# Raw-Bass fused GNN aggregation plus top-2 mixture-of-experts kernel, five engines synchronised by hand-counted semaphores

A Trainium2 kernel in raw Bass, reviewed for correctness before it was run.

## The reference

~~~python
import numpy as np
import jax
import jax.numpy as jnp
def _softmax(x, axis=-1):
    return jax.nn.softmax(x, axis=axis)
def _gelu(x):
    return jax.nn.gelu(x, approximate=True)
def _silu(x):
    return jax.nn.silu(x)
def _sigmoid(x):
    return jax.nn.sigmoid(x)
def _layernorm(x, axis=-1, eps=1e-05):
    m = jnp.mean(x, axis=axis, keepdims=True)
    v = jnp.var(x, axis=axis, keepdims=True)
    return (x - m) / jnp.sqrt(v + eps)
def _scatter_add(tgt, idx, src, axis=0):
    return tgt.at[idx].add(src)
def _segment_sum(src, seg, n):
    return jax.ops.segment_sum(src, seg, n)
kernel_name = 'mk_adj_ffn_d1_adj_r2_e9e28b'
def setup_inputs(seed: int=0):
    np.random.seed(seed)
    _w = jnp.asarray
    def _rec_inputs():
        import jax
        import jax.numpy as jnp
        _gk = jax.random.key(seed)
        x = -0.0002928 + 1 * jax.random.normal(jax.random.fold_in(_gk, 1), (4096, 128), jnp.float32)
        _a = jax.random.bernoulli(jax.random.fold_in(_gk, 2), 0.000976562, (4096, 4096))
        _a = jnp.logical_or(_a, jnp.swapaxes(_a, -1, -2))
        _a = jnp.logical_or(_a, jnp.eye(4096, dtype=bool))
        adj = _a.astype(jnp.int32)
        return (x, adj)
    x, adj = _rec_inputs()
    def _L0_gnn_setup():
        import jax, jax.numpy as jnp
        import numpy as np
        N = 8192
        F_IN = 128
        F_OUT = 128
        key = jax.random.key(seed)
        k1, k2, k3 = jax.random.split(key, 3)
        x = jax.random.normal(k1, (N, F_IN), dtype=jnp.float32)
        adj = jax.random.randint(k2, (N, N), 0, 2, dtype=jnp.int32)
        stdv = np.sqrt(6.0 / (2 * F_IN + F_OUT)).astype(np.float32)
        weight = jax.random.uniform(k3, (2 * F_IN, F_OUT), dtype=jnp.float32, minval=-stdv, maxval=stdv)
        bias = jnp.zeros((F_OUT,), dtype=jnp.float32)
        return {'x': x, 'adj': adj, 'weight': weight, 'bias': bias}
    _L0_gnn_all = _L0_gnn_setup()
    _L0_gnn_in = {k: v for k, v in _L0_gnn_all.items() if k in ('weight', 'bias')}
    del _L0_gnn_all
    def _L0_ffn_setup():
        import math
        import jax, jax.numpy as jnp
        import numpy as np
        CAPACITY_FACTOR = 1.25
        TOP_K = 2
        LN_EPS = 1e-05
        def _layer_norm(x, gamma, beta):
            mu = jnp.mean(x, axis=-1, keepdims=True)
            var = jnp.var(x, axis=-1, keepdims=True)
            return (x - mu) * jax.lax.rsqrt(var + LN_EPS) * gamma + beta
        key = jax.random.key(seed)
        ks = jax.random.split(key, 4)
        B, S, D, F, E = (8, 2048, 128, 256, 8)
        x = jax.random.normal(ks[0], (B, S, D), dtype=jnp.float32)
        Wr = jax.random.normal(ks[1], (D, E), dtype=jnp.float32) / np.sqrt(D)
        br = jnp.zeros((E,), jnp.float32)
        W1 = jax.random.normal(ks[2], (E, D, F), dtype=jnp.float32) / np.sqrt(D)
        b1 = jnp.zeros((E, F), jnp.float32)
        W2 = jax.random.normal(ks[3], (E, F, D), dtype=jnp.float32) / np.sqrt(F)
        b2 = jnp.zeros((E, D), jnp.float32)
        gamma = jnp.ones((D,), jnp.float32)
        beta = jnp.zeros((D,), jnp.float32)
        return {'x': x, 'Wr': Wr, 'br': br, 'W1': W1, 'b1': b1, 'W2': W2, 'b2': b2, 'gamma': gamma, 'beta': beta}
    _L0_ffn_all = _L0_ffn_setup()
    _L0_ffn_in = {k: v for k, v in _L0_ffn_all.items() if k in ('Wr', 'br', 'W1', 'b1', 'W2', 'b2', 'gamma', 'beta')}
    del _L0_ffn_all
    return {'x': x, 'adj': adj, 'L0_gnn_weight': _L0_gnn_in['weight'], 'L0_gnn_bias': _L0_gnn_in['bias'], 'L0_ffn_Wr': _L0_ffn_in['Wr'], 'L0_ffn_br': _L0_ffn_in['br'], 'L0_ffn_W1': _L0_ffn_in['W1'], 'L0_ffn_b1': _L0_ffn_in['b1'], 'L0_ffn_W2': _L0_ffn_in['W2'], 'L0_ffn_b2': _L0_ffn_in['b2'], 'L0_ffn_gamma': _L0_ffn_in['gamma'], 'L0_ffn_beta': _L0_ffn_in['beta']}
def reference(x, adj, L0_gnn_weight, L0_gnn_bias, L0_ffn_Wr, L0_ffn_br, L0_ffn_W1, L0_ffn_b1, L0_ffn_W2, L0_ffn_b2, L0_ffn_gamma, L0_ffn_beta):
    import jax
    import jax.numpy as jnp
    def _L0_gnn_ref(x, adj, weight, bias):
        import jax, jax.numpy as jnp
        import numpy as np
        N = 8192
        F_IN = 128
        F_OUT = 128
        a = adj.astype(x.dtype)
        deg = jnp.sum(a, axis=1, keepdims=True)
        x1 = a @ x / deg
        n_x = jnp.concatenate([x1, x], axis=1)
        return n_x @ weight + bias
    def _L0_ffn_ref(x, Wr, br, W1, b1, W2, b2, gamma, beta):
        import math
        import jax, jax.numpy as jnp
        import numpy as np
        CAPACITY_FACTOR = 1.25
        TOP_K = 2
        LN_EPS = 1e-05
        def _layer_norm(x, gamma, beta):
            mu = jnp.mean(x, axis=-1, keepdims=True)
            var = jnp.var(x, axis=-1, keepdims=True)
            return (x - mu) * jax.lax.rsqrt(var + LN_EPS) * gamma + beta
        B, S, D = x.shape
        E = Wr.shape[1]
        N = B * S
        K = TOP_K
        logits = jnp.mean(x, axis=1) @ Wr + br
        routing_weights = jax.nn.softmax(logits, axis=-1)
        capacity = float(math.ceil(N * CAPACITY_FACTOR / E))
        expected_loads = routing_weights.sum(axis=0) * (N / B)
        scale = jnp.where(expected_loads > capacity, capacity / expected_loads, 1.0)
        routing_weights = jax.nn.softmax(routing_weights * scale, axis=-1)
        rw_tok = jnp.broadcast_to(routing_weights[:, None, :], (B, S, E)).reshape(N, E)
        top_w, top_i = jax.lax.top_k(rw_tok, K)
        top_w = jax.nn.softmax(top_w, axis=-1)
        xf = x.reshape(N, D)
        h = jax.nn.gelu(jnp.einsum('nd,edf->enf', xf, W1) + b1[:, None, :], approximate=False)
        y = jnp.einsum('enf,efd->end', h, W2) + b2[:, None, :]
        w_dense = jnp.zeros((N, E), x.dtype).at[jnp.arange(N)[:, None], top_i].add(top_w)
        out = jnp.einsum('ne,end->nd', w_dense, y).reshape(B, S, D)
        out = _layer_norm(out + x, gamma, beta)
        return out
    x = x + _L0_gnn_ref(_layernorm(x, axis=-1), adj, L0_gnn_weight, L0_gnn_bias)
    x = x + _L0_ffn_ref(_layernorm(x, axis=-1)[None], L0_ffn_Wr, L0_ffn_br, L0_ffn_W1, L0_ffn_b1, L0_ffn_W2, L0_ffn_b2, L0_ffn_gamma, L0_ffn_beta)[0]
    return x
_drawn_inputs = setup_inputs
def setup_inputs(seed=0):
    import zlib
    import numpy as np
    out = dict(_drawn_inputs(seed))
    spreads = {'L0_gnn_bias': (0.0, 0.1),
     'L0_ffn_br': (0.0, 0.8),
     'L0_ffn_b1': (0.0, 0.426),
     'L0_ffn_b2': (0.0, 0.323),
     'L0_ffn_gamma': (1.0, 0.2),
     'L0_ffn_beta': (0.0, 0.1)}
    factors = {'L0_ffn_Wr': 8.0}
    for name, (base, spread) in spreads.items():
        noise = np.random.default_rng([zlib.crc32(name.encode()), seed]).standard_normal(out[name].shape)
        drawn = base * np.exp(spread * noise) if base else spread * noise
        out[name] = jnp.asarray(drawn.astype(out[name].dtype))
    for name, factor in factors.items():
        out[name] = (out[name] * factor).astype(out[name].dtype)
    return out
~~~

## The kernel

A first version; none has passed the check yet.

The kernel runs the whole layer on one core. It streams the int32 adjacency in 16 double-buffered row blocks, casts to fp16 pairs, turns 32×32 blocks on the Vector engine and aggregates a high/low fp16 split of the scaled, normalised features. Residual, second layernorm and transposes are software-pipelined behind the aggregation, and degrees come from the cast's accumulator output. It then computes the single batch-wide routing decision and gathers only the two chosen experts. The dense FFN, final layernorm and store run over eight double-buffered chunks, reusing the adjacency buffers as scratch.

~~~python
import math
from contextlib import ExitStack
import concourse.bass as bass
from concourse import mybir
from concourse.alu_op_type import AluOpType as ALU
F32 = mybir.dt.float32
F16 = mybir.dt.float16
I32 = mybir.dt.int32
U32 = mybir.dt.uint32
ACT = mybir.ActivationFunctionType
AX = mybir.AxisListType
def gnn_moe_kernel(nc, x, adj, gnn_weight, gnn_bias, Wr, br, W1, b1, W2, b2, gamma, beta, out):
    P = 128
    Q, L = 4, 32
    N, D = x.shape
    E, _, F = W1.shape
    T = N // P
    QS = N // Q
    NB = T // 2
    BR = QS // NB
    SPLIT = 4096.0
    EPS = 1e-5
    CAPACITY = float(math.ceil(N * 1.25 / E))
    TOPK = 2
    NC = F // P
    HC = TOPK * NC
    TC = 4
    NF = T // TC
    FW = TC * P
    PEEL = 4
    with ExitStack() as ctx:
        def sb(name, shape, dt=F32):
            return ctx.enter_context(nc.sbuf_tensor(name, shape, dt))
        def sem(name):
            return ctx.enter_context(nc.semaphore(name))
        adj_raw = [sb(f"adj_raw{s}", [P, Q, 2, QS], I32) for s in range(2)]
        adj_pair = sb("adj_pair", [P, Q, QS, 2], F16)
        adj_t = [sb(f"adj_t{s}", [P, Q, L, 2 * L], F16) for s in range(2)]
        deg_part = [sb(f"deg_part{s}", [P, Q, 2]) for s in range(2)]
        deg_spread = [sb(f"deg_spread{s}", [P, 2, Q, L // 2, 2]) for s in range(2)]
        xs_parts = sb("xs_parts", [P, T, 2, D], F16)
        x_res = sb("x_res", [P, T, D])
        xs = sb("xs", [P, T, D])
        xn_t = sb("xn_t", [P, T * P])
        w1_all = sb("w1_all", [P, E * F])
        b1_rows = sb("b1_rows", [E * NC, P])
        b1_all = sb("b1_all", [P, E * NC])
        wg = sb("wg", [P, 2, D])
        bg_row = sb("bg_row", [1, D])
        wr = sb("wr", [P, E])
        br_all = sb("br_all", [P, E])
        gamma_all = sb("gamma_all", [P, D])
        beta_all = sb("beta_all", [P, D])
        ident = sb("ident", [P, P])
        lane_mask = sb("lane_mask", [P, L])
        split_const = sb("split_const", [P, P])
        neg_half = sb("neg_half", [P, T])
        bn6 = sb("bn6", [P, T, 6])
        mv1 = sb("mv1", [P, T, 2])
        rstd1 = sb("rstd1", [P, T])
        bn6b = sb("bn6b", [P, 2, 6])
        xs_stage = [sb(f"xs_stage{s}", [P, 2, D]) for s in range(2)]
        x2_stage = [sb(f"x2_stage{s}", [P, 2, D]) for s in range(2)]
        xn_stage = [sb(f"xn_stage{s}", [P, 2, D]) for s in range(2)]
        mv2 = [sb(f"mv2_{s}", [P, 2, 2]) for s in range(2)]
        var2 = sb("var2", [P, 2])
        rstd2 = [sb(f"rstd2_{s}", [P, 2]) for s in range(2)]
        rdeg = sb("rdeg", [P, 2])
        agg_sb = sb("agg_sb", [P, 2 * P])
        xs_t = sb("xs_t", [P, 2 * P])
        col_sum = sb("col_sum", [P, NB])
        route = sb("route", [P, 24, E])
        top_idx = sb("top_idx", [P, 8], U32)
        b1_sel = sb("b1_sel", [P, TOPK, NC])
        b2_sel = sb("b2_sel", [P, D])
        free2 = adj_pair[:, :, :, :].rearrange("p k s e -> p (k s e)").bitcast(F32)
        w1_sel = free2[:, 0:TOPK * F]
        w2_sel = free2[:, TOPK * F:TOPK * F + HC * D].rearrange("p (k d) -> p k d", k=HC)
        free = adj_raw[0][:, :, :, :].rearrange("p k e s -> p (k e s)").bitcast(F32)
        hid = [[free[:, (s * HC + k) * FW:(s * HC + k + 1) * FW] for k in range(HC)] for s in range(2)]
        w2_all = free[:, 2 * HC * FW:2 * HC * FW + E * NC * D].rearrange("p (k d) -> p k d", k=E * NC)
        b2_all = free[:, 2 * HC * FW + E * NC * D:2 * HC * FW + E * NC * D + E * D]
        free1 = adj_raw[1][:, :, :, :].rearrange("p k e s -> p (k e s)").bitcast(F32)
        def slots(n):
            return [free1[:, (n + s) * FW:(n + s + 1) * FW].rearrange("p (t d) -> p t d", t=TC) for s in range(2)]
        skip, ysum, centred, result = slots(0), slots(2), slots(4), slots(6)
        bn6c = [sb(f"bn6c{s}", [P, TC, 6]) for s in range(2)]
        mv3 = [sb(f"mv3_{s}", [P, TC, 2]) for s in range(2)]
        var3 = [sb(f"var3_{s}", [P, TC]) for s in range(2)]
        rstd3 = [sb(f"rstd3_{s}", [P, TC]) for s in range(2)]
        bank = [ctx.enter_context(nc.psum_tensor(f"bank{i}", [P, 512], F32)) for i in range(8)]
        p_agg = [bank[0], bank[1]]
        p_xst, p_xnt, p_nb, p_self, p_deg = bank[2], bank[3], bank[4], bank[5], bank[6]
        p_logit = bank[7]
        x_in = sem("x_in")
        weights_in = sem("weights_in")
        late_in = sem("late_in")
        self_staged = sem("self_staged")
        xn2_kept = sem("xn2_kept")
        adj_in = [[sem(f"adj_in{s}_{k}") for k in range(Q)] for s in range(2)]
        consts_done = sem("consts_done")
        pool_step = sem("pool_step")
        bn1_done = sem("bn1_done")
        stats1_done = sem("stats1_done")
        rstd1_done = sem("rstd1_done")
        norm1_done = sem("norm1_done")
        high_done = sem("high_done")
        low_done = sem("low_done")
        cast_done = sem("cast_done")
        turned = sem("turned")
        spread_done = sem("spread_done")
        agg_done = sem("agg_done")
        xst_done = sem("xst_done")
        agg_copied = sem("agg_copied")
        proj_done = sem("proj_done")
        self_added = sem("self_added")
        x2_done = sem("x2_done")
        bn2_done = sem("bn2_done")
        stats2_done = sem("stats2_done")
        var2_done = sem("var2_done")
        rstd2_done = sem("rstd2_done")
        norm2_done = sem("norm2_done")
        xnt_done = sem("xnt_done")
        xnt_copied = sem("xnt_copied")
        beta_added = sem("beta_added")
        chain = sem("chain")
        wr_scaled = sem("wr_scaled")
        b1_turned = sem("b1_turned")
        logits_done = sem("logits_done")
        exp_asked = sem("exp_asked")
        exp_done = sem("exp_done")
        sel_done = sem("sel_done")
        hid_mm_done = sem("hid_mm_done")
        gelu_done = sem("gelu_done")
        y_mm_done = sem("y_mm_done")
        skip_done = sem("skip_done")
        ysum_done = sem("ysum_done")
        bn3_done = sem("bn3_done")
        stats3_done = sem("stats3_done")
        var3_done = sem("var3_done")
        rstd3_done = sem("rstd3_done")
        centred_done = sem("centred_done")
        result_done = sem("result_done")
        stored = sem("stored")
        x_q = x.rearrange("(q b a) f -> q a b f", q=Q, b=T, a=L)
        out_q = out.rearrange("(q b a) f -> q a b f", q=Q, b=T, a=L)
        adj_v = adj.rearrange("(k n c e) (q s) -> n k q c e s", k=Q, n=NB, c=L, e=2, q=Q)
        block = ctx.enter_context(nc.Block())
        def live(b):
            return not isinstance(b, int) or 0 <= b < NB
        def load_adj(eng, b, s, quadrants):
            for k in range(Q):
                for q in quadrants:
                    eng.dma_start(adj_raw[s][32 * q:32 * q + 32, k, :, :], adj_v[b, k, q]).then_inc(adj_in[s][k], 16)
        @block.sync
        def _(sp):
            for q in range(Q):
                sp.dma_start(x_res[32 * q:32 * q + 32, :, :], x_q[q]).then_inc(x_in, 16)
            for s in range(2):
                load_adj(sp, s, s, (0, 1))
            with sp.Fori(2, NB - 1, 2) as b0:
                for s in range(2):
                    b = b0 + s
                    sp.wait_ge(cast_done, 8 * b - 8)
                    load_adj(sp, b, s, (0, 1))
            for f in range(NF):
                sp.wait_ge(result_done, TC * (f + 1))
                for q in range(Q):
                    sp.dma_start(out_q[q][:, TC * f:TC * f + TC, :], result[f % 2][32 * q:32 * q + 32, :, :])\
                      .then_inc(stored, 16)
            sp.wait_ge(stored, 16 * Q * NF)
        @block.scalar
        def _(act):
            for s in range(2):
                load_adj(act, s, s, (2, 3))
            for g in range(4):
                act.wait_ge(norm1_done, 8 * (g + 1))
                act.activation(xs_parts[:, 8 * g:8 * g + 8, 0, :], xs[:, 8 * g:8 * g + 8, :], ACT.Copy)\
                   .then_inc(high_done, 1)
            def step(g, s):
                if live(g):
                    if not isinstance(g, int) or g >= 2:
                        act.wait_ge(spread_done, 2 * g - 2)
                    for k in range(Q):
                        act.wait_ge(adj_in[s][k], 32 * (g - s) + 64)
                        if not isinstance(g, int) or g >= 1:
                            act.wait_ge(turned, 4 * g - 3 + k)
                        for e in range(2):
                            act.activation(adj_pair[:, k, :, e], adj_raw[s][:, k, e, :], ACT.Copy,
                                           accum_out=deg_part[s][:, k, e:e + 1]).then_inc(cast_done, 1)
                if live(g - 3):
                    b = g - 3
                    act.wait_ge(xnt_done, b + 1)
                    act.activation(xn_t[:, bass.ds(b * 2 * P, 2 * P)], p_xnt[:, 0:2 * P], ACT.Copy,
                                   accum_out=col_sum[:, bass.ds(b, 1)]).then_inc(xnt_copied, 1)
                if live(g - 1):
                    b = g - 1
                    if not isinstance(b, int) or b >= 1:
                        act.wait_ge(proj_done, b)
                    act.wait_ge(agg_done, b + 1)
                    act.activation(agg_sb[:, :].rearrange("p (h k a) -> p k h a", h=2, k=Q),
                                   p_agg[1 - s][:, 0:2 * P].rearrange("p (k h a) -> p k h a", k=Q, h=2), ACT.Copy)\
                       .then_inc(agg_copied, 1)
                    act.wait_ge(xst_done, b + 1)
                    act.activation(xs_t[:, :], p_xst[:, 0:2 * P], ACT.Copy).then_inc(agg_copied, 1)
            def refill(g, s):
                act.wait_ge(cast_done, 8 * g + 8)
                load_adj(act, g + 2, s, (2, 3))
            for g in range(PEEL):
                step(g, g % 2)
                refill(g, g % 2)
            with act.Fori(PEEL, NB - 3, 2) as g0:
                for s in range(2):
                    step(g0 + s, s)
                    refill(g0 + s, s)
            for g in range(NB - 2, NB + 3):
                step(g, g % 2)
            act.wait_ge(exp_asked, 1)
            act.activation(route[:, 2, :], route[:, 0, :], ACT.Exp, bias=route[:, 1, 0:1],
                           accum_out=route[:, 3, 0:1]).then_inc(exp_done, 1)
            act.wait_ge(exp_asked, 2)
            act.activation(route[:, 10, :], route[:, 8, :], ACT.Exp, bias=route[:, 9, 0:1],
                           accum_out=route[:, 11, 0:1]).then_inc(exp_done, 1)
            act.wait_ge(exp_asked, 3)
            act.activation(route[:, 15, 0:TOPK], route[:, 13, 0:TOPK], ACT.Exp, bias=route[:, 14, 0:1],
                           accum_out=route[:, 16, 0:1]).then_inc(exp_done, 1)
            act.wait_ge(sel_done, 1)
            def gelus(f, s):
                for k in range(HC):
                    act.wait_ge(hid_mm_done, HC * f + k + 1)
                    if k == 0 and (not isinstance(f, int) or f >= 2):
                        act.wait_ge(y_mm_done, TC * f - TC)
                    act.activation(hid[s][k], bank[k][:, :], ACT.Gelu, bias=b1_sel[:, k // NC, k % NC:k % NC + 1])\
                       .then_inc(gelu_done, 1)
            gelus(0, 0)
            gelus(1, 1)
            with act.Fori(2, NF - 1, 2) as f0:
                gelus(f0, 0)
                gelus(f0 + 1, 1)
        @block.gpsimd
        def _(pool):
            for dst, src in (
                    (wg[:, :, :], gnn_weight.rearrange("(h f) o -> f h o", h=2)),
                    (bg_row[0:1, :], gnn_bias.unsqueeze(0)),
                    (wr[:, :], Wr),
                    (br_all[:, :], br.partition_broadcast(P)),
                    (gamma_all[:, :], gamma.partition_broadcast(P)),
                    (beta_all[:, :], beta.partition_broadcast(P)),
                    (w1_all[:, :].rearrange("d (e f) -> d e f", e=E), W1.rearrange("e d f -> d e f")),
                    (b1_rows[:, :], b1.rearrange("e (c f) -> (e c) f", c=NC))):
                pool.dma_start(dst, src).then_inc(weights_in, 16)
            pool.memset(ident[:, :], 0.0).then_inc(pool_step, 1)
            pool.memset(neg_half[:, :], -0.5).then_inc(pool_step, 1)
            pool.memset(split_const[:, :], SPLIT).then_inc(consts_done, 1)
            pool.wait_ge(pool_step, 2)
            pool.affine_select(out=ident[:, :], in_=ident[:, :], compare_op=ALU.not_equal, fill=1.0, base=0,
                               pattern=[[-1, P]], channel_multiplier=1).then_inc(consts_done, 1)
            pool.wait_ge(consts_done, 2)
            pool.tensor_tensor(lane_mask[:, :], ident[:, 0:L], ident[:, L:2 * L], ALU.add).then_inc(pool_step, 1)
            for q in range(2, Q):
                pool.wait_ge(pool_step, q + 1)
                pool.tensor_tensor(lane_mask[:, :], lane_mask[:, :], ident[:, q * L:q * L + L], ALU.add)\
                    .then_inc(pool_step, 1)
            pool.wait_ge(pool_step, 5)
            for g in range(4):
                r = rstd1[:, 8 * g:8 * g + 8]
                pool.wait_ge(stats1_done, 8 * (g + 1))
                pool.tensor_scalar(r, mv1[:, 8 * g:8 * g + 8, 1], EPS, None, ALU.add).then_inc(pool_step, 1)
                pool.wait_ge(pool_step, 5 + 3 * g + 1)
                pool.tensor_tensor(r, r, neg_half[:, 0:8], ALU.pow).then_inc(pool_step, 1)
                pool.wait_ge(pool_step, 5 + 3 * g + 2)
                pool.tensor_scalar(r, r, SPLIT, None, ALU.mult).then_inc(pool_step, 1)
                pool.wait_ge(pool_step, 5 + 3 * g + 3)
                pool.engine_nop().then_inc(rstd1_done, 1)
            def step(g, s):
                if live(g - 2):
                    b = g - 2
                    pool.wait_ge(stats2_done, 2 * b + 2)
                    pool.nop()
                    pool.tensor_scalar(var2[:, :], mv2[s][:, :, 1], EPS, None, ALU.add).then_inc(var2_done, 1)
                    pool.wait_ge(var2_done, b + 1)
                    pool.tensor_tensor(rstd2[s][:, :], var2[:, :], neg_half[:, 0:2], ALU.pow)\
                        .then_inc(rstd2_done, 1)
                if live(g):
                    if not isinstance(g, int) or g >= 2:
                        pool.wait_ge(xst_done, g - 1)
                    pool.tensor_copy(xs_stage[s][:, :, :], xs[:, bass.ds(2 * g, 2), :]).then_inc(self_staged, 1)
                    pool.wait_ge(cast_done, 8 * g + 8)
                    if not isinstance(g, int) or g >= 2:
                        pool.wait_ge(proj_done, g - 1)
                    for h in range(2):
                        pool.tensor_tensor(
                            deg_spread[s][:, h, :, :, :],
                            lane_mask[:, 16 * h:16 * h + 16].unsqueeze(1).unsqueeze(3).broadcast_to([P, Q, 16, 2]),
                            deg_part[s][:, :, :].unsqueeze(2).broadcast_to([P, Q, 16, 2]), ALU.mult)\
                            .then_inc(spread_done, 1)
                if live(g - 2):
                    pool.wait_ge(norm2_done, 2 * b + 2)
                    pool.wait_ge(self_staged, b + 1)
                    pool.tensor_copy(xs[:, bass.ds(2 * b, 2), :], xn_stage[s][:, :, :]).then_inc(xn2_kept, 1)
                    pool.tensor_tensor(x_res[:, bass.ds(2 * b, 2), :], x2_stage[s][:, :, :], beta_all[:, :].unsqueeze(1).broadcast_to([P, 2, D]), ALU.add)\
                        .then_inc(beta_added, 1)
            pool.wait_ge(weights_in, 16 * 8)
            pool.wait_ge(low_done, 4)
            for g in range(PEEL):
                step(g, g % 2)
            with pool.Fori(PEEL, NB - 1, 2) as g0:
                for s in range(2):
                    step(g0 + s, s)
            pool.wait_ge(cast_done, 8 * (NB - 1))
            pool.dma_start(w2_all, W2.rearrange("e (c f) d -> f (e c) d", c=NC)).then_inc(late_in, 16)
            pool.dma_start(b2_all, b2.rearrange("e d -> (e d)").partition_broadcast(P)).then_inc(late_in, 16)
            for g in range(NB, NB + 2):
                step(g, g % 2)
            def skips(f, s):
                pool.tensor_tensor(skip[s], xs[:, bass.ds(TC * f, TC), :],
                                   b2_sel[:, :].unsqueeze(1).broadcast_to([P, TC, D]), ALU.add)\
                    .then_inc(skip_done, 1)
            def rstds(f, s):
                pool.wait_ge(stats3_done, TC * (f + 1))
                pool.nop()
                pool.tensor_scalar(var3[s][:, :], mv3[s][:, :, 1], EPS, None, ALU.add).then_inc(var3_done, 1)
                pool.wait_ge(var3_done, f + 1)
                pool.tensor_tensor(rstd3[s][:, :], var3[s][:, :], neg_half[:, 0:TC], ALU.pow)\
                    .then_inc(rstd3_done, 1)
            pool.wait_ge(sel_done, 1)
            pool.wait_ge(xn2_kept, NB)
            skips(0, 0)
            skips(1, 1)
            with pool.Fori(0, NF - 3, 2) as f0:
                for s in range(2):
                    rstds(f0 + s, s)
                    pool.wait_ge(ysum_done, f0 + s + 1)
                    skips(f0 + s + 2, s)
            rstds(NF - 2, 0)
            rstds(NF - 1, 1)
        @block.vector
        def _(dve):
            dve.wait_ge(x_in, 16 * Q)
            for b0 in range(0, T, 4):
                for b in range(b0, b0 + 4):
                    dve.bn_stats(bn6[:, b, :], x_res[:, b, :]).then_inc(bn1_done, 1)
                for b in range(b0, b0 + 4):
                    dve.wait_ge(bn1_done, b + 1)
                    dve.bn_aggr(mv1[:, b, :], bn6[:, b, :]).then_inc(stats1_done, 1)
            for g in range(4):
                dve.wait_ge(rstd1_done, g + 1)
                for b in range(8 * g, 8 * g + 8):
                    dve.tensor_scalar(xs[:, b, :], x_res[:, b, :], mv1[:, b, 0:1], rstd1[:, b:b + 1],
                                      ALU.subtract, ALU.mult).then_inc(norm1_done, 1)
            for g in range(4):
                dve.wait_ge(high_done, g + 1)
                dve.wait_ge(norm1_done, 8 * (g + 1))
                dve.tensor_tensor(xs_parts[:, 8 * g:8 * g + 8, 1, :], xs[:, 8 * g:8 * g + 8, :],
                                  xs_parts[:, 8 * g:8 * g + 8, 0, :], ALU.subtract).then_inc(low_done, 1)
            def turn(g, s, k):
                dve.wait_ge(cast_done, 8 * g + 2 * k + 2)
                dve.transpose(adj_t[s][:, k, :, :].rearrange("p b r -> p (b r)").bitcast(U32),
                              adj_pair[:, k, :, :].rearrange("p s e -> p (s e)").bitcast(U32)).then_inc(turned, 1)
            def residual_and_stats(b, s):
                dve.wait_ge(proj_done, b + 1)
                if not isinstance(b, int) or b >= 2:
                    dve.wait_ge(beta_added, b - 1)
                dve.scalar_tensor_tensor(x2_stage[s][:, :, :], p_self[:, 0:2 * P].rearrange("p (h d) -> p h d", h=2),
                                         1.0 / SPLIT, x_res[:, bass.ds(2 * b, 2), :], ALU.mult, ALU.add).then_inc(self_added, 1)
                dve.reciprocal(rdeg[:, :], p_deg[:, 0:2]).then_inc(self_added, 1)
                dve.wait_ge(self_added, 2 * b + 2)
                for h in range(2):
                    xh = x2_stage[s][:, h, :]
                    dve.scalar_tensor_tensor(xh, p_nb[:, h * P:h * P + P], rdeg[:, h:h + 1], xh,
                                             ALU.mult, ALU.add).then_inc(x2_done, 1)
                dve.wait_ge(x2_done, 2 * b + 2)
                dve.nop()
                for h in range(2):
                    dve.bn_stats(bn6b[:, h, :], x2_stage[s][:, h, :]).then_inc(bn2_done, 1)
                dve.wait_ge(bn2_done, 2 * b + 2)
                dve.nop()
                for h in range(2):
                    dve.bn_aggr(mv2[s][:, h, :], bn6b[:, h, :]).then_inc(stats2_done, 1)
            def normalise(b, s):
                dve.wait_ge(rstd2_done, b + 1)
                dve.wait_ge(stats2_done, 2 * b + 2)
                if not isinstance(b, int) or b >= 2:
                    dve.wait_ge(xnt_done, b - 1)
                    dve.wait_ge(xn2_kept, b - 1)
                for h in range(2):
                    dve.tensor_scalar(xn_stage[s][:, h, :],
                                      x2_stage[s][:, h, :],
                                      mv2[s][:, h, 0:1], rstd2[s][:, h:h + 1],
                                      ALU.subtract, ALU.mult).then_inc(norm2_done, 1)
            def step(g, s):
                if live(g - 2):
                    residual_and_stats(g - 2, s)
                if live(g):
                    if not isinstance(g, int) or g >= 2:
                        dve.wait_ge(agg_done, g - 1)
                    turn(g, s, 0)
                    turn(g, s, 1)
                if live(g - 2):
                    normalise(g - 2, s)
                if live(g):
                    turn(g, s, 2)
                    turn(g, s, 3)
            for g in range(PEEL):
                step(g, g % 2)
            with dve.Fori(PEEL, NB - 1, 2) as g0:
                for s in range(2):
                    step(g0 + s, s)
            for g in range(NB, NB + 2):
                step(g, g % 2)
            links = [0]
            def link(ins):
                links[0] += 1
                ins.then_inc(chain, 1)
                dve.wait_ge(chain, links[0])
            def row(i, n=E):
                return route[:, i, 0:n]
            dve.wait_ge(weights_in, 16 * 8)
            dve.wait_ge(b1_turned, 1)
            link(dve.tensor_copy(b1_all[:, :], p_logit[:, P:P + E * NC]))
            dve.wait_ge(xnt_copied, NB)
            link(dve.reduce_sum(row(20, 1), col_sum[:, :], AX.X))
            dve.tensor_scalar(row(21), wr[:, :], row(20, 1), 1.0 / (N * SPLIT), ALU.mult, ALU.mult).then_inc(wr_scaled, 1)
            dve.wait_ge(logits_done, 1)
            link(dve.tensor_tensor(row(0), p_logit[:, 0:E], br_all[:, :], ALU.add))
            link(dve.reduce_max(row(17, 1), row(0), AX.X))
            dve.tensor_scalar(row(1, 1), row(17, 1), -1.0, None, ALU.mult).then_inc(exp_asked, 1)
            dve.wait_ge(exp_done, 1)
            link(dve.reciprocal(row(4, 1), row(3, 1)))
            link(dve.tensor_scalar(row(5), row(2), row(4, 1), None, ALU.mult))
            link(dve.tensor_scalar(row(6), row(5), float(N), None, ALU.mult))
            link(dve.reciprocal(row(7), row(6)))
            link(dve.tensor_scalar(row(18), row(7), CAPACITY, 1.0, ALU.mult, ALU.min))
            link(dve.tensor_tensor(row(8), row(5), row(18), ALU.mult))
            link(dve.reduce_max(row(17, 1), row(8), AX.X))
            dve.tensor_scalar(row(9, 1), row(17, 1), -1.0, None, ALU.mult).then_inc(exp_asked, 1)
            dve.wait_ge(exp_done, 2)
            link(dve.reciprocal(row(4, 1), row(11, 1)))
            link(dve.tensor_scalar(row(12), row(10), row(4, 1), None, ALU.mult))
            link(dve.max(row(13), row(12)))
            link(dve.max_index(top_idx[:, :], row(13), row(12)))
            dve.tensor_scalar(row(14, 1), row(13, 1), -1.0, None, ALU.mult).then_inc(exp_asked, 1)
            chosen = [dve.value_load(top_idx[0:1, k:k + 1], min_val=0, max_val=E - 1) for k in range(TOPK)]
            for k in range(TOPK):
                dve.tensor_copy(w1_sel[:, k * F:k * F + F], w1_all[:, bass.ds(chosen[k] * F, F)])
                dve.tensor_copy(b1_sel[:, k, :], b1_all[:, bass.ds(chosen[k] * NC, NC)])
            dve.wait_ge(exp_done, 3)
            dve.wait_ge(late_in, 32)
            link(dve.reciprocal(row(4, 1), row(16, 1)))
            link(dve.tensor_scalar(row(19, TOPK), row(15, TOPK), row(4, 1), None, ALU.mult))
            for k in range(TOPK):
                dve.tensor_scalar(w2_sel[:, NC * k:NC * k + NC, :], w2_all[:, bass.ds(chosen[k] * NC, NC), :],
                                  route[:, 19, k:k + 1], None, ALU.mult)
            link(dve.tensor_scalar(b2_sel[:, :], b2_all[:, bass.ds(chosen[0] * D, D)], route[:, 19, 0:1], None,
                                   ALU.mult))
            dve.scalar_tensor_tensor(b2_sel[:, :], b2_all[:, bass.ds(chosen[1] * D, D)], route[:, 19, 1:2],
                                     b2_sel[:, :], ALU.mult, ALU.add).then_inc(sel_done, 1)
            def finish(f, s):
                dve.wait_ge(y_mm_done, TC * f + TC)
                dve.wait_ge(skip_done, f + 1)
                dve.tensor_tensor(ysum[s], bank[4 + s][:, :].rearrange("p (t d) -> p t d", t=TC), skip[s],
                                  ALU.add).then_inc(ysum_done, 1)
                dve.wait_ge(ysum_done, f + 1)
                dve.nop()
                for t in range(TC):
                    dve.bn_stats(bn6c[s][:, t, :], ysum[s][:, t, :]).then_inc(bn3_done, 1)
                dve.wait_ge(bn3_done, TC * f + TC)
                dve.nop()
                for t in range(TC):
                    dve.bn_aggr(mv3[s][:, t, :], bn6c[s][:, t, :]).then_inc(stats3_done, 1)
            def emit(f, s):
                dve.wait_ge(stats3_done, TC * f + TC)
                for t in range(TC):
                    dve.scalar_tensor_tensor(centred[s][:, t, :], ysum[s][:, t, :], mv3[s][:, t, 0:1],
                                             gamma_all[:, :], ALU.subtract, ALU.mult).then_inc(centred_done, 1)
                dve.wait_ge(rstd3_done, f + 1)
                dve.wait_ge(beta_added, NB)
                if not isinstance(f, int) or f >= 2:
                    dve.wait_ge(stored, 16 * Q * f - 16 * Q)
                for t in range(TC):
                    dve.wait_ge(centred_done, TC * f + t + 1)
                    dve.scalar_tensor_tensor(result[s][:, t, :], centred[s][:, t, :], rstd3[s][:, t:t + 1],
                                             x_res[:, bass.ds(TC * f + t, 1), :].rearrange("p o d -> p (o d)"),
                                             ALU.mult, ALU.add).then_inc(result_done, 1)
            finish(0, 0)
            finish(1, 1)
            emit(0, 0)
            emit(1, 1)
            with dve.Fori(2, NF - 1, 2) as f0:
                finish(f0, 0)
                finish(f0 + 1, 1)
                emit(f0, 0)
                emit(f0 + 1, 1)
        @block.tensor
        def _(pe):
            pe.wait_ge(weights_in, 16 * 8)
            pe.wait_ge(consts_done, 2)
            pe.transpose(p_logit[:, P:P + E * NC], b1_rows[:, :], ident[0:E * NC, 0:E * NC]).then_inc(b1_turned, 1)
            def aggregate(g, s):
                pe.wait_ge(turned, 4 * g + 4)
                if not isinstance(g, int) or g >= 2:
                    pe.wait_ge(agg_copied, 2 * g - 2)
                for b in range(T):
                    if isinstance(g, int) and g == 0 and b % 8 == 0:
                        pe.wait_ge(low_done, b // 8 + 1)
                    for part in range(2):
                        mm = pe.matmul(p_agg[s][:, 0:2 * P].rearrange("p (k r) -> p k r", k=Q), xs_parts[:, b, part, :],
                                       adj_t[s][:, :, b, :], start=(b == 0 and part == 0),
                                       stop=(b == T - 1 and part == 1))
                mm.then_inc(agg_done, 1)
                if not isinstance(g, int) or g >= 1:
                    pe.wait_ge(agg_copied, 2 * g)
                pe.wait_ge(self_staged, g + 1)
                for h in range(2):
                    mm = pe.transpose(p_xst[:, h * P:h * P + P], xs_stage[s][:, h, :], ident[:, :])
                mm.then_inc(xst_done, 1)
            def project(b):
                pe.wait_ge(agg_copied, 2 * b + 2)
                if not isinstance(b, int) or b >= 1:
                    pe.wait_ge(x2_done, 2 * b)
                for h in range(2):
                    pe.matmul(p_nb[:, h * P:h * P + P], agg_sb[:, h * P:h * P + P], wg[:, 0, :], start=True, stop=True)
                for h in range(2):
                    pe.matmul(p_self[:, h * P:h * P + P], xs_t[:, h * P:h * P + P], wg[:, 1, :],
                              start=True, stop=False)
                    pe.matmul(p_self[:, h * P:h * P + P], split_const[0:1, :], bg_row[0:1, :],
                              start=False, stop=True)
                pe.wait_ge(spread_done, 2 * b + 2)
            def counts(b, s):
                for h in range(2):
                    mm = pe.matmul(p_deg[:, h:h + 1], deg_spread[s][:, h, :, :, :].rearrange("p k a e -> p (k a e)"),
                                   split_const[:, 0:1], start=True, stop=True)
                mm.then_inc(proj_done, 1)
            def turn_xn(b, s):
                pe.wait_ge(norm2_done, 2 * b + 2)
                if not isinstance(b, int) or b >= 1:
                    pe.wait_ge(xnt_copied, b)
                for h in range(2):
                    mm = pe.transpose(p_xnt[:, h * P:h * P + P], xn_stage[s][:, h, :], ident[:, :])
                mm.then_inc(xnt_done, 1)
            def step(g, s):
                if live(g):
                    aggregate(g, s)
                if live(g - 1):
                    project(g - 1)
                    counts(g - 1, 1 - s)
                if live(g - 2):
                    turn_xn(g - 2, s)
            for g in range(2):
                step(g, g % 2)
            with pe.Fori(2, NB - 1, 2) as g0:
                for s in range(2):
                    step(g0 + s, s)
            for g in range(NB, NB + 2):
                step(g, g % 2)
            pe.wait_ge(wr_scaled, 1)
            pe.matmul(p_logit[:, 0:E], split_const[:, :], route[:, 21, :], start=True, stop=True).then_inc(logits_done, 1)
            pe.wait_ge(sel_done, 1)
            def hidden(f):
                for k in range(HC):
                    if not isinstance(f, int) or f >= 1:
                        pe.wait_ge(gelu_done, HC * f - HC + k + 1)
                    pe.matmul(bank[k][:, :], w1_sel[:, k * P:k * P + P], xn_t[:, bass.ds(f * FW, FW)],
                              start=True, stop=True).then_inc(hid_mm_done, 1)
            def combine(f, s):
                if not isinstance(f, int) or f >= 2:
                    pe.wait_ge(ysum_done, f - 1)
                pe.wait_ge(gelu_done, HC * f + HC)
                for t in range(TC):
                    for k in range(HC):
                        mm = pe.matmul(bank[4 + s][:, t * P:t * P + P], hid[s][k][:, t * P:t * P + P],
                                       w2_sel[:, k, :], start=(k == 0), stop=(k == HC - 1))
                    mm.then_inc(y_mm_done, 1)
            hidden(0)
            hidden(1)
            combine(0, 0)
            with pe.Fori(1, NF - 2, 2) as f0:
                hidden(f0 + 1)
                combine(f0, 1)
                hidden(f0 + 2)
                combine(f0 + 1, 0)
            combine(NF - 1, 1)
_INS = ['x', 'adj', 'L0_gnn_weight', 'L0_gnn_bias', 'L0_ffn_Wr', 'L0_ffn_br', 'L0_ffn_W1', 'L0_ffn_b1',
        'L0_ffn_W2', 'L0_ffn_b2', 'L0_ffn_gamma', 'L0_ffn_beta']
_OUTS = [((4096, 128), 'float32')]
def kernel(**inputs):
    import numpy as _np
    import concourse.bacc as _bacc
    from concourse import mybir as _mybir
    from concourse.bass_utils import run_bass_kernel_spmd as _run
    nc = _bacc.Bacc("TRN2", target_bir_lowering=False, num_devices=1)
    arrays, args = {}, []
    for name in _INS:
        a = _np.ascontiguousarray(inputs[name])
        arrays[f"in_{name}_dram"] = a
        args.append(nc.dram_tensor(f"in_{name}_dram", a.shape, _mybir.dt.from_np(a.dtype), kind="ExternalInput").ap())
    for i, (shape, dtype) in enumerate(_OUTS):
        dt = _mybir.dt.from_np(_np.dtype(dtype))
        args.append(nc.dram_tensor(f"out_{i}_dram", shape, dt, kind="ExternalOutput").ap())
    gnn_moe_kernel(nc, *args)
    r = _run(nc, [arrays], core_ids=[0])
    return r.results[0]["out_0_dram"]
~~~

## The check

The check is the build for the chip, then a run in the instruction-level simulator with its race detector on. The run must end, and the outputs must be finite and agree with the reference within bounds. The ways it can end:

A. it passes
B. a data race: two accesses to the same memory (SBUF, PSUM or DRAM) that nothing orders, a PSUM bank conflict among them
C. a semaphore race: a wait that different increments can meet, or an increment or clear that is not ordered with a wait and can change what the wait sees
D. deadlock or hang: instructions wait on each other for ever, whether the build finds the cycle, the simulator stops, or the run times out
E. NaN or inf turns up in an output or on the way
F. wrong values: finite, but they differ from the reference by more than the check allows
G. a read of memory that was never written or still holds another tile's data, or an access out of bounds
H. the build refuses the kernel: no space, an operand or instruction that the hardware rules do not allow, or a check of the builder such as low-precision accumulation
I. the chip stops the program with an error

## The review, before the run

**Sizes.** SBUF adds up to about 206,200 bytes per partition, under the roughly 208 KiB usable. The eight PSUM tensors fill exactly eight banks. The overlays fit: `free` uses 7168 of 8192 words, `free1` 4096 of 8192, and `free2` 1024 of 4096.

**Layout.** Partition `32q+a`, block `b` is node `1024q+32b+a` in `x_q`, `adj_t` and `xs_parts`. The `agg_sb` rearrange and the `(k a e)` order of `deg_spread` give the same node order, so `p_nb`, `p_self` and `p_deg` line up. The 4096 scale cancels in `rdeg` and in `1.0 / SPLIT`.

**Loop coverage.**
- SP loads blocks 2..15; ACT refills 2..15 and steps 0..18.
- Pool, DVE and PE step 0..17.
- In the FFN, `hidden`, `combine`, `gelus`, `skips`, `rstds`, `finish` and `emit` each cover f = 0..7.

**Main pipeline.**
- `adj_in[s][k]` gains 64 per trip, and the wait is `32 * (g - s) + 64`. The next load needs `cast_done` at `8 * b - 8`, so no later load can contribute to this wait.
- `adj_pair` is guarded by `turned >= 4 * g - 3 + k`, and `adj_t` by `agg_done >= g - 1`.
- `deg_part` is guarded by `spread_done >= 2 * g - 2`, and `deg_spread` by `proj_done >= g - 1`.
- `xn_stage` waits for both `xnt_done` and `xn2_kept` at `b - 1`. `x2_stage` waits for `beta_added` at `b - 1`.
- Banks 0–3 are read only by ACT and banks 4–6 only by DVE. PE rewrites them after `agg_copied`, `xnt_copied` or `x2_done`.
- Every cross-engine wait at step g points to an earlier step, or to an earlier part of step g. No cycle was found.

**Routing.** The DVE chain is linked by `chain`, and each exp is bracketed by `exp_asked` and `exp_done`. Experts over capacity all scale to about 0.15625. Top-2 then depends on how duplicates are ranked and on `max_index` returning distinct indices, which is a modest value risk.

**FFN compute.** `hid[s]` is protected by `y_mm_done >= TC * f - TC`, and bank `4+s` by `ysum_done >= f - 1`. `skip[s]` is protected by `ysum_done`. Accumulation groups in one bank run one after another, so `start=True` never clears an open group.

**Other DMA semaphores.** `x_in` (64), `weights_in` (128) and `late_in` (32) are only ever waited for at their full totals, so completion order does not matter.

**Least trusted: `stored`.** SP issues four stores per chunk, each adding 16 to one semaphore:

`sp.wait_ge(result_done, TC * (f + 1))`, then `.then_inc(stored, 16)`.

SP never waits for chunk f's stores before issuing chunk f+1's. DVE reuses `result[s]` behind `dve.wait_ge(stored, 16 * Q * f - 16 * Q)`.

At f = 2 this wait is for 64. DVE ran `emit(0, 0)` and `emit(1, 1)` before it, so `result_done` can already be 8 and SP may have both chunks in flight. That is eight DMAs and up to 128 on the semaphore. Two stores of chunk 0 plus two of chunk 1 also reach 64, and early engine completions of chunk 1's stores can fill the count while slower engines still read `result[0]` for chunk 0's stores, which `emit(2)` then overwrites. The same holds for f = 3..7: the threshold `64(f-1)` means "chunks 0..f-2 done" only if chunk f-1's stores cannot add to the count early.

Nothing in the code orders them. All eight sit on the SP queue, but the Trainium skill's page "DMA: Bandwidth & Descriptors" says completion is not FIFO per issuing engine and asks for one semaphore per in-flight slot. `adj_in` follows that with a semaphore per slot; `stored` is a single counter over two slots. One semaphore per `result` slot would make each wait unambiguous.

The doubt is whether the detector treats same-queue stores as ordered. If it does, this passes. If it instead judges only the buffer, it would report a data race on `result`.

**Build.** Pool `ALU.pow` and the U32 block transpose are the less common operations; neither is contradicted by anything shown.

Chances: A 29%, B 9%, C 44%, D 3%, E 1%, F 6%, G 1%, H 6%, I 1%.

Forecast: C.

## The result

The version failed with a semaphore race.

~~~text
SemaphoreRace: DVE (I-1588) waits for semaphore $156 stored >= 64, which can be met by SP (I-172) (incremented it to 16), SP (I-173) (incremented it to 32), SP (I-174) (incremented it to 48), SP (I-175) (incremented it to 64) and also by SP (I-177) (incremented it to 80), SP (I-178) (incremented it to 96), SP (I-179) (incremented it to 112), SP (I-180) (incremented it to 128): on hardware the wait may pass after either.
~~~

## The repair

A later version passed the same check. Against the failing version:

~~~diff
--- before.py
+++ after.py
@@ -54,7 +54,8 @@
         ident = sb("ident", [P, P])
         lane_mask = sb("lane_mask", [P, L])
         split_const = sb("split_const", [P, P])
-        neg_half = sb("neg_half", [P, T])
+        neg_half = sb("neg_half", [P, 8])
+        eps_const = sb("eps_const", [P, TC])
         bn6 = sb("bn6", [P, T, 6])
         mv1 = sb("mv1", [P, T, 2])
         rstd1 = sb("rstd1", [P, T])
@@ -94,6 +95,7 @@
         p_logit = bank[7]
         x_in = sem("x_in")
         weights_in = sem("weights_in")
+        eps_set = sem("eps_set")
         late_in = sem("late_in")
         self_staged = sem("self_staged")
         xn2_kept = sem("xn2_kept")
@@ -141,7 +143,7 @@
         rstd3_done = sem("rstd3_done")
         centred_done = sem("centred_done")
         result_done = sem("result_done")
-        stored = sem("stored")
+        stored = [sem(f"stored{s}") for s in range(2)]
         x_q = x.rearrange("(q b a) f -> q a b f", q=Q, b=T, a=L)
         out_q = out.rearrange("(q b a) f -> q a b f", q=Q, b=T, a=L)
         adj_v = adj.rearrange("(k n c e) (q s) -> n k q c e s", k=Q, n=NB, c=L, e=2, q=Q)
@@ -167,8 +169,9 @@
                 sp.wait_ge(result_done, TC * (f + 1))
                 for q in range(Q):
                     sp.dma_start(out_q[q][:, TC * f:TC * f + TC, :], result[f % 2][32 * q:32 * q + 32, :, :])\
-                      .then_inc(stored, 16)
-            sp.wait_ge(stored, 16 * Q * NF)
+                      .then_inc(stored[f % 2], 16)
+            for s in range(2):
+                sp.wait_ge(stored[s], 16 * Q * NF // 2)
         @block.scalar
         def _(act):
             for s in range(2):
@@ -251,6 +254,7 @@
                 pool.dma_start(dst, src).then_inc(weights_in, 16)
             pool.memset(ident[:, :], 0.0).then_inc(pool_step, 1)
             pool.memset(neg_half[:, :], -0.5).then_inc(pool_step, 1)
+            pool.memset(eps_const[:, :], EPS).then_inc(eps_set, 1)
             pool.memset(split_const[:, :], SPLIT).then_inc(consts_done, 1)
             pool.wait_ge(pool_step, 2)
             pool.affine_select(out=ident[:, :], in_=ident[:, :], compare_op=ALU.not_equal, fill=1.0, base=0,
@@ -276,8 +280,7 @@
                 if live(g - 2):
                     b = g - 2
                     pool.wait_ge(stats2_done, 2 * b + 2)
-                    pool.nop()
-                    pool.tensor_scalar(var2[:, :], mv2[s][:, :, 1], EPS, None, ALU.add).then_inc(var2_done, 1)
+                    pool.tensor_tensor(var2[:, :], mv2[s][:, :, 1], eps_const[:, 0:2], ALU.add).then_inc(var2_done, 1)
                     pool.wait_ge(var2_done, b + 1)
                     pool.tensor_tensor(rstd2[s][:, :], var2[:, :], neg_half[:, 0:2], ALU.pow)\
                         .then_inc(rstd2_done, 1)
@@ -301,6 +304,7 @@
                     pool.tensor_tensor(x_res[:, bass.ds(2 * b, 2), :], x2_stage[s][:, :, :], beta_all[:, :].unsqueeze(1).broadcast_to([P, 2, D]), ALU.add)\
                         .then_inc(beta_added, 1)
             pool.wait_ge(weights_in, 16 * 8)
+            pool.wait_ge(eps_set, 1)
             pool.wait_ge(low_done, 4)
             for g in range(PEEL):
                 step(g, g % 2)
@@ -318,8 +322,7 @@
                     .then_inc(skip_done, 1)
             def rstds(f, s):
                 pool.wait_ge(stats3_done, TC * (f + 1))
-                pool.nop()
-                pool.tensor_scalar(var3[s][:, :], mv3[s][:, :, 1], EPS, None, ALU.add).then_inc(var3_done, 1)
+                pool.tensor_tensor(var3[s][:, :], mv3[s][:, :, 1], eps_const[:, :], ALU.add).then_inc(var3_done, 1)
                 pool.wait_ge(var3_done, f + 1)
                 pool.tensor_tensor(rstd3[s][:, :], var3[s][:, :], neg_half[:, 0:TC], ALU.pow)\
                     .then_inc(rstd3_done, 1)
@@ -370,11 +373,9 @@
                     dve.scalar_tensor_tensor(xh, p_nb[:, h * P:h * P + P], rdeg[:, h:h + 1], xh,
                                              ALU.mult, ALU.add).then_inc(x2_done, 1)
                 dve.wait_ge(x2_done, 2 * b + 2)
-                dve.nop()
                 for h in range(2):
                     dve.bn_stats(bn6b[:, h, :], x2_stage[s][:, h, :]).then_inc(bn2_done, 1)
-                dve.wait_ge(bn2_done, 2 * b + 2)
-                dve.nop()
+            def aggregate_stats(s):
                 for h in range(2):
                     dve.bn_aggr(mv2[s][:, h, :], bn6b[:, h, :]).then_inc(stats2_done, 1)
             def normalise(b, s):
@@ -391,10 +392,15 @@
             def step(g, s):
                 if live(g - 2):
                     residual_and_stats(g - 2, s)
+                    dve.wait_ge(bn2_done, 2 * g - 2)
+                if not live(g):
+                    aggregate_stats(s)
                 if live(g):
                     if not isinstance(g, int) or g >= 2:
                         dve.wait_ge(agg_done, g - 1)
                     turn(g, s, 0)
+                    if live(g - 2):
+                        aggregate_stats(s)
                     turn(g, s, 1)
                 if live(g - 2):
                     normalise(g - 2, s)
@@ -455,42 +461,46 @@
                                    ALU.mult))
             dve.scalar_tensor_tensor(b2_sel[:, :], b2_all[:, bass.ds(chosen[1] * D, D)], route[:, 19, 1:2],
                                      b2_sel[:, :], ALU.mult, ALU.add).then_inc(sel_done, 1)
-            def finish(f, s):
+            def add_up(f, s):
                 dve.wait_ge(y_mm_done, TC * f + TC)
                 dve.wait_ge(skip_done, f + 1)
                 dve.tensor_tensor(ysum[s], bank[4 + s][:, :].rearrange("p (t d) -> p t d", t=TC), skip[s],
                                   ALU.add).then_inc(ysum_done, 1)
                 dve.wait_ge(ysum_done, f + 1)
-                dve.nop()
                 for t in range(TC):
                     dve.bn_stats(bn6c[s][:, t, :], ysum[s][:, t, :]).then_inc(bn3_done, 1)
-                dve.wait_ge(bn3_done, TC * f + TC)
-                dve.nop()
+            def centre(f, s):
                 for t in range(TC):
                     dve.bn_aggr(mv3[s][:, t, :], bn6c[s][:, t, :]).then_inc(stats3_done, 1)
-            def emit(f, s):
                 dve.wait_ge(stats3_done, TC * f + TC)
                 for t in range(TC):
                     dve.scalar_tensor_tensor(centred[s][:, t, :], ysum[s][:, t, :], mv3[s][:, t, 0:1],
                                              gamma_all[:, :], ALU.subtract, ALU.mult).then_inc(centred_done, 1)
+            def emit(f, s):
                 dve.wait_ge(rstd3_done, f + 1)
-                dve.wait_ge(beta_added, NB)
+                dve.wait_ge(centred_done, TC * f + TC)
                 if not isinstance(f, int) or f >= 2:
-                    dve.wait_ge(stored, 16 * Q * f - 16 * Q)
+                    dve.wait_ge(stored[s], 8 * Q * (f - s))
                 for t in range(TC):
-                    dve.wait_ge(centred_done, TC * f + t + 1)
                     dve.scalar_tensor_tensor(result[s][:, t, :], centred[s][:, t, :], rstd3[s][:, t:t + 1],
                                              x_res[:, bass.ds(TC * f + t, 1), :].rearrange("p o d -> p (o d)"),
                                              ALU.mult, ALU.add).then_inc(result_done, 1)
-            finish(0, 0)
-            finish(1, 1)
-            emit(0, 0)
-            emit(1, 1)
-            with dve.Fori(2, NF - 1, 2) as f0:
-                finish(f0, 0)
-                finish(f0 + 1, 1)
-                emit(f0, 0)
-                emit(f0 + 1, 1)
+            def pipelined(f, s):
+                add_up(f, s)
+                dve.wait_ge(bn3_done, TC * f + TC)
+                emit(f - 1, 1 - s)
+                centre(f, s)
+            dve.wait_ge(beta_added, NB)
+            add_up(0, 0)
+            dve.wait_ge(bn3_done, TC)
+            centre(0, 0)
+            pipelined(1, 1)
+            pipelined(2, 0)
+            with dve.Fori(3, NF - 2, 2) as f0:
+                pipelined(f0, 1)
+                pipelined(f0 + 1, 0)
+            pipelined(NF - 1, 1)
+            emit(NF - 1, 1)
         @block.tensor
         def _(pe):
             pe.wait_ge(weights_in, 16 * 8)
~~~

## Which parts matter

Each of these was run through the same check:

- only the part of the repair at lines 57 to 97 (from `neg_half = sb("neg_half", [P, T])`) of the failing version: failed with a semaphore race, as before
- the repair without its part at lines 279 to 304 (from `pool.nop()`) of the failing version: passed the check

## Why

**The fault.** One semaphore, `stored`, counts the stores out of both `result` slots. For each chunk f, SP waits `sp.wait_ge(result_done, TC * (f + 1))` and then issues four stores, each with `.then_inc(stored, 16)`. SP does not wait for chunk f's stores before it issues chunk f+1's.

DVE reuses a slot behind `dve.wait_ge(stored, 16 * Q * f - 16 * Q)`. With Q = 4 the threshold is 64(f − 1). The value 64 occurs only at f = 2, the first trip of the FFN loop, where `emit(f0, 0)` writes `result[0]`. The wait is meant to say that chunk 0's four stores are done.

**How the message arises.**
- `emit(0, 0)` and `emit(1, 1)` come before the loop in DVE order, so `result_done` can be 8 when DVE reaches the wait.
- SP's waits for 4 and then 8 are then both satisfiable, so eight stores may be in flight, worth up to 128 on `stored`.
- The message matches this count. I-172 to I-175 take the semaphore to 64 (chunk 0), and I-177 to I-180 take it to 128 (chunk 1).
- Only the first four should satisfy the wait, but increments from the second four can fill the count in their place.

The thresholds for f = 3 to 7 have the same weakness, since chunk f−1's stores may be in flight. The tool named only the first.

**What removes it.** Three changes work together:
- the declaration `stored = [sem(f"stored{s}") for s in range(2)]`;
- SP's `.then_inc(stored[f % 2], 16)` with its closing wait per slot;
- DVE's `dve.wait_ge(stored[s], 8 * Q * (f - s))`.

At f = 2 the wait asks `stored[0]` for 64, which is chunk 0 alone. At f = 6 it asks for 192, which is chunks 0, 2 and 4. Chunk f's own stores also use `stored[s]`, but they need `result_done` of 4(f + 1), and DVE raises that only after this wait. The total that can have been issued on the semaphore equals the threshold, so the wait passes only when every intended store has landed. The closing wait is 256 per slot, four chunks of 64. This cures the race; it does not merely quiet the check.

**What has nothing to do with it.**
- The declarations of `eps_const` and `eps_set` and the smaller `neg_half`, alone, failed as before.
- The repair without the Pool step's change from `tensor_scalar` to `tensor_tensor`, and without the `eps_set` wait, passed. That part is not needed.
- By reading, the matching change in `rstds` does not touch `stored`.
- The dropped DVE `nop`s and the split into `add_up`, `centre` and `pipelined` do not cure it either. In the new order `emit(1, 1)` still precedes `emit(2, 0)`, so a single `stored` would stay ambiguous (not run).

**What is not settled.** No run holds the `stored` lines alone. The smallest repair supported by reading is those three changes on the failing version (not run). Making SP wait for each chunk's stores before issuing the next would also remove the ambiguity, at the cost of overlap (not run).

## On a chip

Yes, it could do harm: DVE could overwrite `result[0]` with chunk 2 while some DMA engines still read it for chunk 0, putting wrong rows in `out`. The Trainium skill's page "DMA: Bandwidth & Descriptors" says the DMA engines finish independently, so two in-flight DMAs on one semaphore can fill a count early, and it reports stale data from this on trn2 in another program. How often this kernel's timing would expose it is not shown.

## The review in hindsight

The review forecast C and named the right semaphore, wait and trip. The deciding step was to put numbers on the first loop trip: "At f = 2 this wait is for 64", then to count that eight stores worth 128 could already be outstanding because `emit(0, 0)` and `emit(1, 1)` run first. Its example, "Two stores of chunk 0 plus two of chunk 1 also reach 64", is the ambiguity the tool reported.

It also did not accept the shared SP queue as an ordering, and compared `stored` with `adj_in`, which has a semaphore per slot. The remedy it proposed, one semaphore per `result` slot, is the one in the repair.

The 29% left on a pass rested on whether same-queue stores count as ordered; the message, with all eight stores issued by SP, settles that they do not here.

## What to carry to other kernels

When a double-buffered store or load loop counts completions on one semaphore, add up every increment that may have been issued on it by the moment of the wait, landed or in flight, including those of the other slot, and leave out transfers that are themselves held back until the threshold is reached. If that total exceeds the threshold, the wait does not identify which transfers finished, even when all come from one queue. Use one semaphore per slot, and check that the next transfer on the same slot cannot be issued until after the wait.
